# A change to a kernel

A Trainium2 kernel in raw Bass. Each change is traced through the code before it is run; then its result is given, and at the end why.

## The inputs

From the reference program:

~~~python
kernel_name = 'mk_dlrm_tower_d1_rec_r8_4a1598'
~~~

The reference program's inputs, by name, type and shape:

~~~text
r_dense_t: float32 [512, 256]
ids: int32 [512, 26]
tbl_0: float32 [1250, 64]
tbl_1: float32 [125000, 64]
tbl_2: float32 [125000, 64]
tbl_3: float32 [125000, 64]
tbl_4: float32 [1250, 64]
tbl_5: float32 [12500, 64]
tbl_6: float32 [1250, 64]
tbl_7: float32 [1000, 64]
tbl_8: float32 [12500, 64]
tbl_9: float32 [12500, 64]
tbl_10: float32 [1000, 64]
tbl_11: float32 [1000, 64]
tbl_12: float32 [1000, 64]
tbl_13: float32 [12500, 64]
tbl_14: float32 [1000, 64]
tbl_15: float32 [12500, 64]
tbl_16: float32 [12500, 64]
tbl_17: float32 [1250, 64]
tbl_18: float32 [1250, 64]
tbl_19: float32 [1250, 64]
tbl_20: float32 [1000, 64]
tbl_21: float32 [12500, 64]
tbl_22: float32 [1000, 64]
tbl_23: float32 [1250, 64]
tbl_24: float32 [1000, 64]
tbl_25: float32 [1000, 64]
W_top1: float32 [768, 512]
b_top1: float32 [512]
W_top2: float32 [512, 256]
b_top2: float32 [256]
W_top3: float32 [256, 1]
L0_rec_Wd: float32 [128, 256]
L0_rec_gd: float32 [128]
L0_rec_bd: float32 [128]
L0_rec_Ws: float32 [128, 64]
L0_rec_gs: float32 [128]
L0_rec_bs: float32 [128]
L0_rec_Wsi: float32 [32, 26]
L0_rec_gsi: float32 [32]
L0_rec_bsi: float32 [32]
L0_rec_Wl: float32 [512, 528]
L0_rec_gl: float32 [512]
L0_rec_bl: float32 [512]
~~~

## The kernel

This version passes the check below.

~~~python
from contextlib import ExitStack
import concourse.bass as bass
from concourse import mybir
F32 = mybir.dt.float32
F32R = mybir.dt.float32r
BF16 = mybir.dt.bfloat16
I32 = mybir.dt.int32
ALU = mybir.AluOpType
ACT = mybir.ActivationFunctionType
AX_X = mybir.AxisListType.X
P = 128
B = 512
N = 26
D = 64
E = 128
PR = 32
DD = 256
MAXD, DIMS = 512, 384
H1, H2 = 512, 256
EPS = 1e-5
BB = P // PR
R = BB * N
GT = 4
GB = BB * GT
KS = 8
TB = GB * KS
TILES = B // TB
G_LAG, S_LAG, Y_LAG, YN_LAG, Z_LAG = 1, 2, 3, 4, 5
OUTPUTS, NORMALISE, LAYER1, LAYER2, LAYER3 = 14, 18, 18, 22, 23
OUTPUT_PARTS = (0, 1, 9, 18, 27)
LAYER1_PARTS = (0, 2, 8, 14, 20)
ACT_SPREAD = ((8, 0, (0, 1)), (9, 0, (2, 3)), (12, 1, (0, 1)), (13, 1, (2,)))
DVE_SPREAD = ((13, 1, (3,)),)
SPLIT = (11, 14)
LAST_ACT_SPREAD = ((8, 0, (0, 1)), (9, 0, (2, 3)), (12, 1, (0, 1)))
LAST_DVE_SPREAD = ((12, 1, (2, 3)),)
LAST_SPLIT = (10, 13)
FILL = ()
BACK = LAYER3 // KS
STEPS = (TILES - 2) * KS + LAYER3 + 1
QC = 8
YW = PR + 2
NSPLIT = 9
COLS = {}
def _cols():
    at = 0
    for name, width in [("wsi", PR), ("gs", 1), ("gd", 1), ("bd", 1), ("gp", 1), ("bp", 1), ("gq", QC + 1),
                        ("bq", QC), ("gl", 3), ("bl", 3), ("b1", 4), ("b2", 2), ("w3", 2), ("bs", E)]:
        COLS[name] = (at, at + width)
        at += width
    return at
NPAR = _cols()
CC = {}
def _ccols():
    at = 0
    for name, width in [("ident", P), ("centre", P), ("ones", P), ("eps", 1), ("block", BB), ("mp", PR),
                        ("mq", QC * PR), ("split", 6)]:
        CC[name] = (at, at + width)
        at += width
    return at
NCON = _ccols()
def dlrm_program(nc, table, ids, par_d, con_d, ws_d, wd_d, dense_d, wl_d, wx_d, w1_d, w2_d, out):
    with ExitStack() as ctx:
        def sb(name, shape, dt=F32):
            return ctx.enter_context(nc.sbuf_tensor(name, shape, dt))
        def sem(name):
            return ctx.enter_context(nc.semaphore(name))
        par = sb("par", [P, NPAR])
        con = sb("con", [P, NCON])
        idx_all = sb("idx_all", [R, B // BB + 1], I32)
        idx = sb("idx", [R, KS, GT], I32)
        pace = sb("pace", [R, 1], I32)
        ws2 = sb("ws2", [P, P])
        wsc = sb("wsc", [P, P])
        wsg = sb("wsg", [P, P])
        wst = sb("wst", [P, P])
        wst_hi = sb("wst_hi", [P, P], F32R)
        wst_lo = sb("wst_lo", [P, P], F32R)
        gram = sb("gram", [P, P])
        wsic = sb("wsic", [P, PR])
        fold = sb("fold", [R, BB, PR])
        wd = sb("wd", [P, 2, E])
        dense = sb("dense", [P, 2, B])
        wl_raw = sb("wl_raw", [P, QC + 1, MAXD])
        wl_part = sb("wl_part", [P, 2, MAXD])
        wl_last = sb("wl_last", [P, MAXD])
        wl_hi = sb("wl_hi", [P, QC + 1, MAXD], F32R)
        wl_lo = sb("wl_lo", [P, QC + 1, MAXD], F32R)
        w1 = sb("w1", [P, 5, H1])
        w2 = sb("w2", [P, 4, H2])
        bs_row = sb("bs_row", [NSPLIT, E], BF16)
        sw_row = sb("sw_row", [NSPLIT, GB, PR], BF16)
        split_in = sb("split_in", [NSPLIT, E + PR])
        split_rest = sb("split_rest", [NSPLIT, 2, E + PR])
        split_part = sb("split_part", [NSPLIT, 3, E + PR], BF16)
        split_sel = sb("split_sel", [NSPLIT, 2, E + PR])
        mean = sb("mean", [P, 8])
        wl_mean = sb("wl_mean", [P, QC + 1])
        wl_bias = sb("wl_bias", [P, QC + 1])
        wl_pass = sb("wl_pass", [P, MAXD])
        fold_mean = sb("fold_mean", [P, 4])
        gg = sb("gg", [P, QC + 1])
        sel = sb("sel", [P, QC, PR + 1])
        sel2 = sb("sel2", [P, QC, PR])
        xt = sb("xt", [P, B])
        xrow = sb("xrow", [P, 4, E])
        xsq = sb("xsq", [P, E])
        xvar = sb("xvar", [P, 4])
        xstd = sb("xstd", [P, 4])
        xrstd = sb("xrstd", [P, 4])
        emb = sb("emb", [R, KS, GT * D])
        embt = sb("embt", [P, 2, 2 * R])
        prod = sb("prod", [R, GT, D])
        evar = sb("evar", [R, 2, GT])
        estd = sb("estd", [R, 2, GT])
        erstd = sb("erstd", [R, 2, GT])
        embs = sb("embs", [R, 2, GT * D])
        smat = sb("smat", [P, 2, GB * PR], F32R)
        ysq = sb("ysq", [P, GB, PR])
        yvar = sb("yvar", [P, 2, GB])
        ystd = sb("ystd", [P, 2, GB])
        yrstd = sb("yrstd", [P, 2, GB])
        yn = sb("yn", [P, 2, GB, YW])
        zs = sb("zs", [P, B // GB, GT, YW])
        feat = sb("feat", [P, QC + 1, B])
        feat_hi = sb("feat_hi", [P, QC + 1, TB], F32R)
        feat_lo = sb("feat_lo", [P, QC + 1, TB], F32R)
        zsq = sb("zsq", [P, MAXD])
        zvar = sb("zvar", [P, 1])
        zstd = sb("zstd", [P, 1])
        zrstd = sb("zrstd", [P, 1])
        zrow = sb("zrow", [P, 3, P])
        zn = sb("zn", [P, 3, TB])
        h1 = sb("h1", [P, 4, TB])
        h2 = sb("h2", [P, 2, TB])
        y_out = sb("y_out", [1, B])
        def pb(name):
            return ctx.enter_context(nc.psum_tensor(name, [P, 512], F32))
        ps_t, ps_g, ps_s, ps_z, ps_a, ps_b = (pb(f"ps_{n}") for n in "tgszab")
        ps_y = [pb(f"ps_y{n}") for n in range(2)]
        tail_zt = (ps_t, ps_g, ps_s)
        tail_l1 = (ps_y[0], ps_y[1], ps_b, ps_z)
        tail_l2 = (ps_t, ps_g)
        def pv(name, rows=P):
            a, b = COLS[name]
            return par[0:rows, a:b]
        def cv(name, rows=P):
            a, b = CC[name]
            return con[0:rows, a:b]
        ids_in, par_in, con_in, ws_in = sem("ids_in"), sem("par_in"), sem("con_in"), sem("ws_in")
        dense_in, wd_in, wx_in, w1_in, w2_in = sem("dense_in"), sem("wd_in"), sem("wx_in"), sem("w1_in"), sem("w2_in")
        wl_in = [sem(f"wl_in{n}") for n in range(4)]
        emb_in = [sem(f"emb_in{k}") for k in range(KS)]
        out_done = sem("out_done")
        idx_done = sem("idx_done")
        cleared = sem("cleared")
        chain = sem("chain")
        ones_set, table_warm = sem("ones_set"), sem("table_warm")
        wsc_mm, gram_mm, wst_mm, sw_mm = sem("wsc_mm"), sem("gram_mm"), sem("wst_mm"), sem("sw_mm")
        fold_done = sem("fold_done")
        wsic_done, wsc_done, wsg_done = sem("wsic_done"), sem("wsc_done"), sem("wsg_done")
        wd_done, group_weights, rows_done = sem("wd_done"), sem("group_weights"), sem("rows_done")
        x_mm, xvar_done, xstd_done, xrow_done = sem("x_mm"), sem("xvar_done"), sem("xstd_done"), sem("xrow_done")
        xt_mm, xt_done, xsum_mm, xsum_done = sem("xt_mm"), sem("xt_done"), sem("xsum_mm"), sem("xsum_done")
        sel_done, fold_mm, wsum_done, wl_bias_done = sem("sel_done"), sem("fold_mm"), sem("wsum_done"), sem("wl_bias_done")
        fold_mean_done, wl_split = sem("fold_mean_done"), sem("wl_split")
        feat_hi_done, feat_lo_done = sem("feat_hi_done"), sem("feat_lo_done")
        wl_scaled, wl_folded = sem("wl_scaled"), sem("wl_folded")
        t_done, embt_done, quad_done, evar_done = sem("t_done"), sem("embt_done"), sem("quad_done"), sem("evar_done")
        estd_done, embs_done, s_done = sem("estd_done"), sem("embs_done"), sem("s_done")
        smat_hi, smat_lo = sem("smat_hi"), sem("smat_lo")
        y_done, ysq_done, yvar_done, ystd_done = sem("y_done"), sem("ysq_done"), sem("yvar_done"), sem("ystd_done")
        prod_done, erstd_done, yrstd_done, zrstd_done = sem("prod_done"), sem("erstd_done"), sem("yrstd_done"), sem("zrstd_done")
        yn_done, z_done, zs_done = sem("yn_done"), sem("z_done"), sem("zs_done")
        feat_act, feat_dve = sem("feat_act"), sem("feat_dve")
        wl_done, zsq_done, zrow_done, zt_mm = sem("wl_done"), sem("zsq_done"), sem("zrow_done"), sem("zt_mm")
        zstd_done, zn_done, l1_done, h1_done = sem("zstd_done"), sem("zn_done"), sem("l1_done"), sem("h1_done")
        h1_dve, h2_dve = sem("h1_dve"), sem("h2_dve")
        l2_done, h2_done, l3_done, y_ready = sem("l2_done"), sem("h2_done"), sem("l3_done"), sem("y_ready")
        block = ctx.enter_context(nc.Block())
        def wait(eng, s, value):
            if not isinstance(value, int) or value > 0:
                eng.wait_ge(s, value)
        def has(s):
            return not isinstance(s, int) or 0 <= s < TILES * KS
        def at(s, n):
            return isinstance(s, int) and s == n
        def tile_work(i, k, works, last_works=()):
            for pieces, first, end in ((works, 0, TILES - 1), (last_works, TILES - 1, TILES)):
                for offset, work in pieces:
                    t = i - offset // KS
                    if offset % KS == k and (first <= t < end if isinstance(t, int) else first == 0):
                        work(t)
        def spread(eng, copy, t, half, blocks, done):
            wait(eng, zs_done, KS * t + 4 * (half + 1))
            src = zs[:, bass.ds(KS * t + 4 * half, 4), :, :].rearrange("p k r c -> p c (k r)")
            dst = feat[:, :, bass.ds(TB * t + TB // 2 * half, TB // 2)].rearrange("p c (m j) -> p c m j", j=BB)
            for u in blocks:
                n = QC + 1 if u < 2 else QC
                for j in range(BB):
                    last = copy(dst[u * PR:(u + 1) * PR, 0:n, :, j], src[j * PR:(j + 1) * PR, u:u + 4 * (n - 1) + 1:4, :])
            last.then_inc(done, 1)
        def run_steps(eng, step):
            for i in range(BACK):
                for k in range(KS):
                    step(i, k)
            with eng.Fori(BACK, TILES) as i:
                for k in range(KS):
                    step(i, k)
            for s in range(TILES * KS, STEPS):
                step(s // KS, s % KS)
        @block.sync
        def _(sp):
            sp.dma_start(idx_all[:, :], ids).then_inc(ids_in, 16)
            sp.dma_start(ws2[:, :], ws_d).then_inc(ws_in, 16)
            sp.dma_start(con[:, :], con_d).then_inc(con_in, 16)
            sp.dma_start(par[:, :], par_d).then_inc(par_in, 16)
            sp.dma_start(wd[:, :, :], wd_d).then_inc(wd_in, 16)
            for n in range(4):
                if n > 1:
                    sp.wait_ge(emb_in[n - 2], 16 * GT)
                if n == 2:
                    sp.dma_start(dense[:, :, :], dense_d).then_inc(dense_in, 16)
                sp.dma_start(wl_raw[:, 2 * n:2 * n + 2, :], wl_d[:, 2 * n:2 * n + 2, :]).then_inc(wl_in[n], 16)
            sp.wait_ge(cleared, 2)
            sp.dma_start(wl_raw[0:PR, QC, :], wx_d).then_inc(wx_in, 16)
            for n in range(2):
                sp.wait_ge(emb_in[2 + n], 16 * GT)
                cs = slice(3 * n, 3 + 2 * n)
                sp.dma_start(w1[:, cs, :], w1_d[:, cs, :]).then_inc(w1_in, 16)
            sp.wait_ge(emb_in[4], 16 * GT)
            sp.dma_start(w2[:, :, :], w2_d).then_inc(w2_in, 16)
            sp.wait_ge(y_ready, TILES)
            sp.dma_start(out, y_out[0:1, :]).then_inc(out_done, 16)
            sp.wait_ge(out_done, 16)
        @block.gpsimd
        def _(pool):
            nc.gpsimd.memset(gram[:, :], 0.0).then_inc(cleared, 1)
            nc.gpsimd.memset(wl_raw[:, QC, :], 0.0).then_inc(cleared, 1)
            nc.gpsimd.memset(feat[:, QC, :], 0.0).then_inc(cleared, 1)
            nc.gpsimd.memset(wl_last[:, :], 0.0).then_inc(cleared, 1)
            pool.wait_ge(ids_in, 16)
            base = idx_all[:, B // BB:B // BB + 1]
            def gather_tile(i):
                for k in range(KS):
                    if k % 4 == 0:
                        wait(pool, embs_done, KS * i - KS + k + 4)
                        nc.gpsimd.tensor_tensor(idx[:, k:k + 4, :].rearrange("p k t -> p (k t)"),
                                                idx_all[:, bass.ds(KS * GT * i + k * GT, 4 * GT)],
                                                base.to_broadcast([R, 4 * GT]), ALU.add).then_inc(idx_done, 1)
                        pool.wait_ge(idx_done, 2 * i + k // 4 + 1)
                        nc.gpsimd.tensor_tensor(pace[:, :], base, base, ALU.add)
                    for t in range(GT):
                        nc.gpsimd.indirect_dma_start(
                            emb[:, k, t * D:(t + 1) * D], None, table,
                            bass.IndirectOffsetOnAxis(ap=idx[:, k, t:t + 1], axis=0)
                        ).then_inc(emb_in[k], 16)
            gather_tile(0)
            with pool.Fori(1, TILES) as i:
                gather_tile(i)
        @block.tensor
        def _(pe):
            mm = nc.tensor.matmul
            pe.wait_ge(con_in, 16)
            pe.wait_ge(ws_in, 16)
            mm(ps_t[:, 0:P], cv("centre"), ws2[:, :], start=True, stop=True).then_inc(wsc_mm, 1)
            pe.wait_ge(wsc_done, 1)
            mm(ps_g[:, 0:P], wsc[:, :], wsc[:, :], start=True, stop=True).then_inc(gram_mm, 1)
            pe.wait_ge(wsg_done, 1)
            nc.tensor.transpose(ps_s[:, 0:P], wsg[:, :], cv("ident")).then_inc(wst_mm, 1)
            pe.wait_ge(wsic_done, 1)
            mm(ps_z[0:NSPLIT, 0:PR], con[0:N, CC["ones"][0]:CC["ones"][0] + NSPLIT], wsic[0:N, :],
               start=True, stop=True).then_inc(sw_mm, 1)
            def x_project():
                pe.wait_ge(wd_done, 1)
                pe.wait_ge(dense_in, 16)
                for m in range(4):
                    for c in range(2):
                        last = mm(ps_a[:, m * E:(m + 1) * E], dense[:, c, m * P:(m + 1) * P], wd[:, c, :],
                                  start=c == 0, stop=c == 1)
                last.then_inc(x_mm, 1)
            def x_transpose():
                pe.wait_ge(xrow_done, 1)
                for m in range(4):
                    last = nc.tensor.transpose(ps_b[:, m * P:(m + 1) * P], xrow[:, m, :], cv("ident"))
                last.then_inc(xt_mm, 1)
            def x_sum():
                pe.wait_ge(xt_done, 1)
                mm(ps_b[0:1, :], con[:, CC["ones"][0]:CC["ones"][0] + 1], xt[:, :], start=True, stop=True).then_inc(xsum_mm, 1)
            def fold_bsi(chunks):
                if chunks[0] == 0:
                    pe.wait_ge(sel_done, 1)
                pe.wait_ge(wl_in[chunks[0] // 2], 16)
                for c in chunks:
                    last = mm(ps_a[0:PR + 1, :], sel[:, c, :], wl_raw[:, c, :], start=c == 0, stop=c == QC - 1)
                if c == QC - 1:
                    last.then_inc(fold_mm, 1)
                    pe.wait_ge(xsum_done, 1)
                    pe.wait_ge(wx_in, 16)
                    mm(ps_b[0:1, :], par[0:PR, COLS["bp"][0]:COLS["bp"][1]], wl_raw[0:PR, QC, :],
                       start=True, stop=True).then_inc(fold_mm, 1)
            first_steps = {1: x_project, 2: x_transpose, 3: lambda: (x_sum(), fold_bsi((0, 1))),
                           **{3 + n: (lambda n=n: fold_bsi((2 * n, 2 * n + 1))) for n in range(1, 4)}}
            products = [(w, feat_hi, c) for c in range(QC + 1) for w in (wl_hi, wl_lo)]
            low_from = len(products)
            products += [(wl_hi, feat_lo, c) for c in range(QC + 1)]
            def outputs(t, part):
                if part == 0:
                    pe.wait_ge(feat_hi_done, 2 * t + 2)
                    pe.wait_ge(wl_folded, 1)
                    wait(pe, zn_done, t)
                for n in range(OUTPUT_PARTS[part], OUTPUT_PARTS[part + 1]):
                    w, f, c = products[n]
                    if n < low_from:
                        pe.wait_ge(wl_split, c + 1)
                    if n == low_from:
                        pe.wait_ge(feat_lo_done, 2 * t + 2)
                    last = mm(ps_a[:, :], f[:, c, :], w[:, c, :], start=n == 0, stop=n == len(products) - 1)
                if part == 3:
                    last.then_inc(wl_done, 1)
            def z_transpose(t):
                pe.wait_ge(zrow_done, t + 1)
                for c in range(3):
                    last = nc.tensor.transpose(ps_a[:, c * TB:(c + 1) * TB], zrow[:, c, :], cv("ident"))
                last.then_inc(zt_mm, 1)
            layer1_products = [(o, c) for o in range(4) for c in (3, 4, 0, 1, 2)]
            def layer1(t, part):
                if part == 0:
                    pe.wait_ge(w1_in, 32)
                    wait(pe, y_ready, t)
                for n in range(LAYER1_PARTS[part], LAYER1_PARTS[part + 1]):
                    o, c = layer1_products[n]
                    if n == 2:
                        pe.wait_ge(zn_done, t + 1)
                    rhs = zn[:, c, :] if c < 3 else dense[:, c - 3, bass.ds(TB * t, TB)]
                    last = mm(ps_b[:, o * TB:(o + 1) * TB], w1[:, c, o * P:(o + 1) * P], rhs, start=c == 3, stop=c == 2)
                if part == 3:
                    last.then_inc(l1_done, 1)
            def layer2(t):
                pe.wait_ge(h1_done, t + 1)
                pe.wait_ge(w2_in, 16)
                for o in range(2):
                    for c in range(4):
                        last = mm(ps_b[:, o * TB:(o + 1) * TB], w2[:, c, o * P:(o + 1) * P], h1[:, c, :],
                                  start=c == 0, stop=c == 3)
                last.then_inc(l2_done, 1)
            def layer3(t):
                pe.wait_ge(h2_done, t + 1)
                for c in range(2):
                    last = mm(ps_b[0:1, 2 * TB:3 * TB], par[:, COLS["w3"][0] + c:COLS["w3"][0] + c + 1], h2[:, c, :],
                              start=c == 0, stop=c == 1)
                last.then_inc(l3_done, 1)
            def step(i, k):
                s = KS * i + k
                if has(s):
                    wait(pe, embt_done, s)
                    for n in range(FILL[s] if isinstance(s, int) and s < len(FILL) else 0):
                        mm(ps_t[:, 2 * P:3 * P], cv("ident"), cv("ident"), start=True, stop=True)
                    pe.wait_ge(emb_in[k], 16 * GT * i + 16 * GT)
                    for h in range(2):
                        last = nc.tensor.transpose(ps_t[:, h * R:(h + 1) * R], emb[:, k, h * P:(h + 1) * P],
                                                   con[0:R, CC["ident"][0]:CC["ident"][0] + R])
                    last.then_inc(t_done, 1)
                g, slot = s - G_LAG, (k - G_LAG) % 2
                if has(g):
                    if at(g, 0):
                        pe.wait_ge(group_weights, 1)
                    pe.wait_ge(embt_done, g + 1)
                    wait(pe, prod_done, g)
                    for h in range(2):
                        last = mm(ps_g[0:R, h * P:(h + 1) * P], embt[:, slot, h * R:(h + 1) * R], gram[:, :],
                                  start=True, stop=True)
                    last.then_inc(quad_done, 1)
                g, slot = s - S_LAG, (k - S_LAG) % 2
                if has(g):
                    if at(g, 0):
                        pe.wait_ge(fold_done, 1)
                    pe.wait_ge(embs_done, g + 1)
                    wait(pe, smat_lo, g)
                    for h in range(2):
                        last = mm(ps_s[:, h * P:(h + 1) * P], embs[:, slot, h * P:(h + 1) * P],
                                  fold[:, :, :], start=True, stop=True)
                    last.then_inc(s_done, 1)
                g, slot = s - Y_LAG, (k - Y_LAG) % 2
                if has(g):
                    if at(g, 0):
                        pe.wait_ge(rows_done, 1)
                    pe.wait_ge(smat_lo, g + 1)
                    wait(pe, yn_done, g - 1)
                    mm(ps_y[slot][:, :], bs_row[:, :], sw_row[:, :, :], start=True, stop=False)
                    mm(ps_y[slot][:, :], wst_hi[:, :], smat[:, slot, :], start=False, stop=False)
                    mm(ps_y[slot][:, :], wst_lo[:, :], smat[:, slot, :], start=False, stop=True).then_inc(y_done, 1)
                g, slot = s - Z_LAG, (k - Z_LAG) % 2
                if has(g):
                    pe.wait_ge(yn_done, g + 1)
                    wait(pe, zs_done, g)
                    for b in range(GB):
                        j, r = b % BB, b // BB
                        last = mm(ps_z[j * PR:(j + 1) * PR, r * YW:(r + 1) * YW], yn[:, slot, b, 0:PR], yn[:, slot, b, :],
                                  start=True, stop=True)
                    last.then_inc(z_done, 1)
                tile_work(i, k, ((LAYER2, layer2),))
                parts = [(OUTPUTS + n, lambda t, n=n: outputs(t, n)) for n in range(4)]
                tile_work(i, k, parts, parts)
                tile_work(i, k, [(NORMALISE, z_transpose)] + [(LAYER1 + n, lambda t, n=n: layer1(t, n)) for n in range(4)]
                          + [(LAYER3, layer3)])
                if isinstance(s, int) and s in first_steps:
                    first_steps[s]()
            run_steps(pe, step)
            def last_tile():
                t = TILES - 1
                def dense_part(o):
                    for c in (3, 4):
                        mm(tail_l1[o][:, 0:TB], w1[:, c, o * P:(o + 1) * P], dense[:, c - 3, TB * t:TB * (t + 1)],
                           start=c == 3, stop=False)
                for part in range(STEPS - OUTPUTS - t * KS, 4):
                    outputs(t, part)
                pe.wait_ge(y_ready, t)
                for o in range(4):
                    dense_part(o)
                for c in range(3):
                    pe.wait_ge(zrow_done, t + c + 1)
                    nc.tensor.transpose(tail_zt[c][:, 0:TB], zrow[:, c, :], cv("ident")).then_inc(zt_mm, 1)
                for c in range(3):
                    pe.wait_ge(zn_done, t + c + 1)
                    for o in range(4):
                        last = mm(tail_l1[o][:, 0:TB], w1[:, c, o * P:(o + 1) * P], zn[:, c, :], start=False, stop=c == 2)
                        if c == 2:
                            last.then_inc(l1_done, 1)
                for c in range(4):
                    if c % 2:
                        pe.wait_ge(h1_dve, (c + 1) // 2)
                    else:
                        pe.wait_ge(h1_done, t + c // 2 + 1)
                    for o in range(2):
                        last = mm(tail_l2[o][:, 0:TB], w2[:, c, o * P:(o + 1) * P], h1[:, c, :], start=c == 0, stop=c == 3)
                        if c == 3:
                            last.then_inc(l2_done, 1)
                pe.wait_ge(h2_done, t + 1)
                pe.wait_ge(h2_dve, 1)
                for c in range(2):
                    last = mm(ps_a[0:1, 0:TB], par[:, COLS["w3"][0] + c:COLS["w3"][0] + c + 1], h2[:, c, :],
                              start=c == 0, stop=c == 1)
                last.then_inc(l3_done, 1)
            last_tile()
        @block.scalar
        def _(act):
            def eps(rows):
                return con[0:rows, CC["eps"][0]:CC["eps"][1]]
            act.wait_ge(ones_set, 1)
            nc.scalar.activation(xstd[:, 0:1], yn[:, 0, 0, PR + 1:PR + 2], ACT.Sqrt).then_inc(table_warm, 1)
            def x_variance():
                act.wait_ge(x_mm, 1)
                for m in range(4):
                    nc.scalar.activation(xsq[:, :], ps_a[:, m * E:(m + 1) * E], ACT.Square,
                                         accum_out=xvar[:, m:m + 1]).then_inc(xvar_done, 1)
                    act.wait_ge(xvar_done, m + 1)
                act.wait_ge(table_warm, 1)
                nc.scalar.activation(xstd[:, :], xvar[:, :], ACT.Sqrt, bias=eps(P), scale=1.0 / E).then_inc(xstd_done, 1)
            def x_affine():
                act.wait_ge(xt_mm, 1)
                nc.scalar.activation(xt[:, :], ps_b[:, :], ACT.Identity, bias=pv("bd"), scale=pv("gd")).then_inc(xt_done, 1)
            def wl_sums(chunks):
                for c in chunks:
                    if c == QC:
                        act.wait_ge(wx_in, 16)
                    else:
                        act.wait_ge(wl_in[c // 2], 16)
                    wait(act, wsum_done, c)
                    nc.scalar.activation(wl_pass[:, :], wl_raw[:, c, :], ACT.Copy, accum_out=wl_mean[:, c:c + 1]).then_inc(wsum_done, 1)
            def folded_weights():
                act.wait_ge(fold_mean_done, 1)
                act.wait_ge(cleared, 4)
                nc.scalar.activation(wl_last[PR:2 * PR, :], ps_a[0:PR, :], ACT.Identity, bias=fold_mean[0:PR, 2:3], scale=pv("gp", PR))
                nc.scalar.activation(wl_last[2 * PR:2 * PR + 1, :], ps_a[PR:PR + 1, :], ACT.Identity, bias=fold_mean[PR:PR + 1, 2:3])
                nc.scalar.activation(wl_last[3 * PR:3 * PR + 1, :], ps_b[0:1, :], ACT.Identity,
                                     bias=fold_mean[0:1, 3:4]).then_inc(wl_folded, 1)
            def wl_scale(chunks):
                act.wait_ge(wl_bias_done, 1)
                act.wait_ge(cleared, 4)
                for c in chunks:
                    rows, part = (P, wl_part[:, c % 2, :]) if c < QC else (PR, wl_last[0:PR, :])
                    wait(act, wl_split, c - 1 if c < QC else 0)
                    for dst in (part, wl_hi[0:rows, c, :]) if c < QC else (part,):
                        nc.scalar.activation(dst, wl_raw[0:rows, c, :], ACT.Identity,
                                             bias=wl_bias[0:rows, c:c + 1], scale=gg[0:rows, c:c + 1]).then_inc(wl_scaled, 1)
                    if c == QC:
                        act.wait_ge(wl_scaled, 2 * QC + 1)
                        act.wait_ge(wl_folded, 1)
                        nc.scalar.activation(wl_hi[:, c, :], wl_last[:, :], ACT.Copy).then_inc(wl_scaled, 1)
            wl_sums((0, 1, 2, 3))
            first_steps = {0: lambda: wl_sums((4, 5)), 1: lambda: (x_variance(), wl_sums((6,))),
                           2: lambda: (x_affine(), wl_sums((7, 8))), 8: folded_weights,
                           **{s: (lambda c=c: wl_scale((c,))) for c, s in enumerate((3, 4, 5, 6, 7, 11, 12, 14, 15))}}
            def copy(dst, src):
                return nc.scalar.activation(dst, src, ACT.Copy)
            def wait_features(t, half):
                last = isinstance(t, int) and t == TILES - 1
                act.wait_ge(feat_act, len(ACT_SPREAD) * t + (len(LAST_ACT_SPREAD) if half and last else 2 * (half + 1)))
                if half:
                    act.wait_ge(feat_dve, len(DVE_SPREAD) * (t + 1))
                wait(act, wl_done, t)
                act.wait_ge(xsum_done, 1)
            def feat_high(t, half):
                rows = bass.ds(TB * t + TB // 2 * half, TB // 2)
                nc.scalar.activation(feat_hi[:, :, half * TB // 2:(half + 1) * TB // 2], feat[:, :, rows], ACT.Copy).then_inc(feat_hi_done, 1)
            def deviation(t):
                act.wait_ge(wl_done, t + 1)
                nc.scalar.activation(zsq[:, :], ps_a[:, :], ACT.Square, accum_out=zvar[:, :]).then_inc(zsq_done, 1)
                act.wait_ge(zsq_done, t + 1)
                nc.scalar.activation(zstd[:, :], zvar[:, :], ACT.Sqrt, bias=eps(P), scale=1.0 / MAXD).then_inc(zstd_done, 1)
            def normalise(t):
                act.wait_ge(zrstd_done, t + 1)
                nc.scalar.activation(zrow[:, :, :], ps_a[:, 0:DIMS], ACT.Copy, scale=zrstd[:, 0:1]).then_inc(zrow_done, 1)
            def affine_z(c, src):
                gl, bl = COLS["gl"][0] + c, COLS["bl"][0] + c
                return nc.scalar.activation(zn[:, c, :], src, ACT.Identity, bias=par[:, bl:bl + 1], scale=par[:, gl:gl + 1])
            def take_transposed(t):
                act.wait_ge(zt_mm, t + 1)
                for c in range(3):
                    last = affine_z(c, ps_a[:, c * TB:(c + 1) * TB])
                last.then_inc(zn_done, 1)
            def relu1(t):
                act.wait_ge(l1_done, t + 1)
                for o in range(4):
                    last = nc.scalar.activation(h1[:, o, :], ps_b[:, o * TB:(o + 1) * TB], ACT.Relu, bias=par[:, COLS["b1"][0] + o:COLS["b1"][0] + o + 1])
                last.then_inc(h1_done, 1)
            def relu2(t):
                act.wait_ge(l2_done, t + 1)
                for o in range(2):
                    last = nc.scalar.activation(h2[:, o, :], ps_b[:, o * TB:(o + 1) * TB], ACT.Relu,
                                                bias=par[:, COLS["b2"][0] + o:COLS["b2"][0] + o + 1])
                last.then_inc(h2_done, 1)
            def result(t):
                act.wait_ge(l3_done, t + 1)
                nc.scalar.activation(y_out[0:1, bass.ds(TB * t, TB)], ps_b[0:1, 2 * TB:3 * TB], ACT.Copy).then_inc(y_ready, 1)
            def step(i, k):
                s = KS * i + k
                if has(s):
                    act.wait_ge(t_done, s + 1)
                    wait(act, quad_done, s - 1)
                    nc.scalar.activation(embt[:, k % 2, :], ps_t[:, 0:2 * R], ACT.Copy).then_inc(embt_done, 1)
                tile_work(i, k, ((NORMALISE, deviation),))
                tile_work(i, k, *([(offset, lambda t, half=half: wait_features(t, half)) for half, offset in enumerate(steps)]
                                  for steps in (SPLIT, LAST_SPLIT)))
                g, slot = s - YN_LAG, (k - YN_LAG) % 2
                if has(g):
                    act.wait_ge(yvar_done, g + 1)
                    nc.scalar.activation(ystd[:, slot, :], yvar[:, slot, :], ACT.Sqrt, bias=eps(P), scale=1.0 / PR).then_inc(ystd_done, 1)
                tile_work(i, k, *([(offset, lambda t, half=half: feat_high(t, half)) for half, offset in enumerate(steps)]
                                  for steps in (SPLIT, LAST_SPLIT)))
                g, slot = s - S_LAG, (k - S_LAG) % 2
                if has(g):
                    act.wait_ge(s_done, g + 1)
                    wait(act, y_done, g - 1)
                    for h in range(2):
                        nc.scalar.activation(smat[0:D, slot, h * 2 * P:(h + 1) * 2 * P], ps_s[h * D:(h + 1) * D, 0:2 * P],
                                             ACT.Copy).then_inc(smat_hi, 1)
                g, slot = s - G_LAG, (k - G_LAG) % 2
                if has(g):
                    act.wait_ge(evar_done, g + 1)
                    nc.scalar.activation(estd[:, slot, :], evar[:, slot, :], ACT.Sqrt, bias=eps(R), scale=1.0 / E).then_inc(estd_done, 1)
                g, slot = s - Y_LAG, (k - Y_LAG) % 2
                if has(g):
                    act.wait_ge(y_done, g + 1)
                    wait(act, yvar_done, g)
                    nc.scalar.activation(ysq[:, :, :], ps_y[slot][:, :], ACT.Square).then_inc(ysq_done, 1)
                tile_work(i, k, ((NORMALISE, normalise), (LAYER3, relu2)))
                g = s - Z_LAG
                if has(g):
                    act.wait_ge(z_done, g + 1)
                    nc.scalar.activation(zs[:, bass.ds(g, 1), :, :], ps_z[:, 0:GT * YW], ACT.Copy).then_inc(zs_done, 1)
                tile_work(i, k, ((NORMALISE, take_transposed), (LAYER1 + 3, relu1), (LAYER3, result)))
                tile_work(i, k, *([(offset, lambda t, half=half, us=us: spread(act, copy, t, half, us, feat_act))
                                   for offset, half, us in steps] for steps in (ACT_SPREAD, LAST_ACT_SPREAD)))
                if isinstance(s, int) and s in first_steps:
                    first_steps[s]()
            run_steps(act, step)
            def last_tile():
                t = TILES - 1
                deviation(t)
                for c in range(3):
                    act.wait_ge(zt_mm, t + c + 1)
                    affine_z(c, tail_zt[c][:, 0:TB]).then_inc(zn_done, 1)
                for o in (0, 2):
                    act.wait_ge(l1_done, t + o + 1)
                    nc.scalar.activation(h1[:, o, :], tail_l1[o][:, 0:TB], ACT.Relu, bias=par[:, COLS["b1"][0] + o:COLS["b1"][0] + o + 1]).then_inc(h1_done, 1)
                act.wait_ge(l2_done, t + 1)
                nc.scalar.activation(h2[:, 0, :], tail_l2[0][:, 0:TB], ACT.Relu,
                                     bias=par[:, COLS["b2"][0]:COLS["b2"][0] + 1]).then_inc(h2_done, 1)
                act.wait_ge(l3_done, t + 1)
                nc.scalar.activation(y_out[0:1, TB * t:TB * (t + 1)], ps_a[0:1, 0:TB], ACT.Copy).then_inc(y_ready, 1)
            last_tile()
        @block.vector
        def _(dve):
            v = nc.vector
            links = [0]
            def link(ins):
                links[0] += 1
                ins.then_inc(chain, 1)
                dve.wait_ge(chain, links[0])
            v.memset(yn[:, :, :, PR + 1], 1.0).then_inc(ones_set, 1)
            dve.wait_ge(par_in, 16)
            dve.wait_ge(wsc_mm, 1)
            v.tensor_copy(wsc[:, :], ps_t[:, 0:P]).then_inc(wsc_done, 1)
            v.tensor_scalar(wsg[:, :], ps_t[:, 0:P], pv("gs"), None, ALU.mult).then_inc(wsg_done, 1)
            link(v.reduce_sum(mean[:, 0:1], pv("wsi"), AX_X))
            link(v.tensor_scalar(mean[:, 1:2], mean[:, 0:1], 1.0 / PR, None, ALU.mult))
            v.tensor_scalar(wsic[:, :], pv("wsi"), mean[:, 1:2], None, ALU.subtract).then_inc(wsic_done, 1)
            dve.wait_ge(gram_mm, 1)
            dve.wait_ge(cleared, 1)
            for h in range(2):
                last = v.tensor_copy(gram[h * D:(h + 1) * D, h * D:(h + 1) * D], ps_g[h * D:(h + 1) * D, h * D:(h + 1) * D])
            last.then_inc(group_weights, 1)
            dve.wait_ge(wsic_done, 1)
            dve.wait_ge(con_in, 16)
            v.tensor_tensor(fold[:, :, :], wsic[0:R, :].unsqueeze(1).to_broadcast([R, BB, PR]),
                            cv("block", R).unsqueeze(2).to_broadcast([R, BB, PR]), ALU.mult).then_inc(fold_done, 1)
            dve.wait_ge(wd_in, 16)
            link(v.reduce_sum(mean[:, 2:4], wd[:, :, :], AX_X))
            link(v.tensor_scalar(mean[:, 4:6], mean[:, 2:4], 1.0 / E, None, ALU.mult))
            for c in range(2):
                last = v.tensor_scalar(wd[:, c, :], wd[:, c, :], mean[:, 4 + c:5 + c], None, ALU.subtract)
            last.then_inc(wd_done, 1)
            dve.wait_ge(wst_mm, 1)
            link(v.tensor_copy(wst_hi[:, :], ps_s[:, 0:P]))
            v.tensor_tensor(wst_lo[:, :], ps_s[:, 0:P], wst_hi[:, :].bitcast(F32), ALU.subtract)
            v.tensor_copy(split_in[:, 0:E], pv("bs", NSPLIT))
            dve.wait_ge(sw_mm, 1)
            link(v.tensor_copy(split_in[:, E:E + PR], ps_z[0:NSPLIT, 0:PR]))
            link(v.tensor_copy(split_part[:, 0, :], split_in[:, :]))
            link(v.tensor_tensor(split_rest[:, 0, :], split_in[:, :], split_part[:, 0, :], ALU.subtract))
            link(v.tensor_copy(split_part[:, 1, :], split_rest[:, 0, :]))
            link(v.tensor_tensor(split_rest[:, 1, :], split_rest[:, 0, :], split_part[:, 1, :], ALU.subtract))
            link(v.tensor_copy(split_part[:, 2, :], split_rest[:, 1, :]))
            mask = cv("split", NSPLIT)
            sides = ((slice(0, E), 0), (slice(E, E + PR), 3))
            for cols_, m in sides:
                last = v.tensor_scalar(split_sel[:, 0, cols_], split_part[:, 0, cols_], mask[:, m:m + 1], None, ALU.mult)
            link(last)
            for n in range(2):
                for cols_, m in sides:
                    last = v.scalar_tensor_tensor(split_sel[:, 1 - n, cols_], split_part[:, 1 + n, cols_],
                                                  mask[:, m + 1 + n:m + 2 + n], split_sel[:, n, cols_], ALU.mult, ALU.add)
                link(last)
            v.tensor_copy(bs_row[:, :], split_sel[:, 0, 0:E])
            v.tensor_copy(sw_row[:, :, :], split_sel[:, 0, E:E + PR].unsqueeze(1).to_broadcast([NSPLIT, GB, PR])).then_inc(rows_done, 1)
            def x_normalise():
                dve.wait_ge(xstd_done, 1)
                link(v.reciprocal(xrstd[:, :], xstd[:, :]))
                v.tensor_tensor(xrow[:, :, :], ps_a[:, :].rearrange("p (m e) -> p m e", e=E),
                                xrstd[:, :].unsqueeze(2).to_broadcast([P, 4, E]), ALU.mult).then_inc(xrow_done, 1)
            def select():
                mp = cv("mp").unsqueeze(1).to_broadcast([P, QC, PR])
                mq = cv("mq").rearrange("p (c m) -> p c m", c=QC)
                bq = pv("bq")
                v.tensor_scalar(gg[:, :], pv("gq"), pv("gp"), None, ALU.mult)
                v.tensor_scalar(sel[:, :, PR], bq, pv("bp"), float(E), ALU.mult, ALU.mult)
                v.tensor_tensor(sel2[:, :, :], mp, bq.unsqueeze(2).to_broadcast([P, QC, PR]), ALU.mult)
                link(v.tensor_scalar(sel[:, :, 0:PR], mq, pv("bp"), None, ALU.mult))
                v.tensor_tensor(sel[:, :, 0:PR], sel[:, :, 0:PR], sel2[:, :, :], ALU.add).then_inc(sel_done, 1)
            def sum_feature():
                dve.wait_ge(xsum_mm, 1)
                dve.wait_ge(cleared, 3)
                v.memset(feat[2 * PR:2 * PR + 1, QC, :], 1.0)
                v.tensor_copy(feat[3 * PR:3 * PR + 1, QC, :], ps_b[0:1, :]).then_inc(xsum_done, 1)
            def wl_biases():
                dve.wait_ge(wsum_done, QC + 1)
                link(v.tensor_tensor(wl_bias[:, :], wl_mean[:, :], gg[:, :], ALU.mult))
                v.tensor_scalar(wl_bias[:, :], wl_bias[:, :], -1.0 / MAXD, None, ALU.mult).then_inc(wl_bias_done, 1)
            def fold_means():
                dve.wait_ge(fold_mm, 2)
                v.reduce_sum(fold_mean[0:PR + 1, 0:1], ps_a[0:PR + 1, :], AX_X)
                link(v.reduce_sum(fold_mean[0:1, 1:2], ps_b[0:1, :], AX_X))
                v.tensor_scalar(fold_mean[0:PR, 2:3], fold_mean[0:PR, 0:1], pv("gp", PR), -1.0 / MAXD, ALU.mult, ALU.mult)
                v.tensor_scalar(fold_mean[PR:PR + 1, 2:3], fold_mean[PR:PR + 1, 0:1], -1.0 / MAXD, None, ALU.mult)
                v.tensor_scalar(fold_mean[0:1, 3:4], fold_mean[0:1, 1:2], -1.0 / MAXD, None, ALU.mult).then_inc(fold_mean_done, 1)
            def wl_low(c):
                dve.wait_ge(wl_scaled, 2 * c + 2)
                part = wl_part[:, c % 2, :] if c < QC else wl_last[:, :]
                v.tensor_tensor(wl_lo[:, c, :], part, wl_hi[:, c, :].bitcast(F32), ALU.subtract).then_inc(wl_split, 1)
            first_steps = {1: x_normalise, 2: lambda: (select(), wl_biases()), 4: lambda: (sum_feature(), wl_low(0)),
                           5: lambda: wl_low(1), 6: lambda: wl_low(2), 7: fold_means, 8: lambda: wl_low(3), 9: lambda: wl_low(4),
                           12: lambda: wl_low(5), 14: lambda: wl_low(6), 15: lambda: (wl_low(7), wl_low(8))}
            def feat_low(t, half):
                dve.wait_ge(feat_hi_done, 2 * t + half + 1)
                part = slice(half * TB // 2, (half + 1) * TB // 2)
                rows = bass.ds(TB * t + TB // 2 * half, TB // 2)
                v.tensor_tensor(feat_lo[:, :, part], feat[:, :, rows], feat_hi[:, :, part].bitcast(F32),
                                ALU.subtract).then_inc(feat_lo_done, 1)
            def invert_deviation(t):
                dve.wait_ge(zstd_done, t + 1)
                v.reciprocal(zrstd[:, :], zstd[:, :]).then_inc(zrstd_done, 1)
            def step(i, k):
                s = KS * i + k
                g, slot, ring = s - G_LAG, (k - G_LAG) % 2, (k - G_LAG) % KS
                rows = emb[:, ring, :].rearrange("p (t d) -> p t d", d=D)
                if has(g):
                    dve.wait_ge(quad_done, g + 1)
                    v.tensor_tensor(prod[:, :, :], ps_g[0:R, 0:GT * D].rearrange("p (t d) -> p t d", d=D), rows, ALU.mult).then_inc(prod_done, 1)
                    dve.wait_ge(prod_done, g + 1)
                    v.reduce_sum(evar[:, slot, :], prod[:, :, :], AX_X).then_inc(evar_done, 1)
                tile_work(i, k, ((NORMALISE, invert_deviation),))
                g, slot = s - YN_LAG, (k - YN_LAG) % 2
                if has(g):
                    dve.wait_ge(ystd_done, g + 1)
                    wait(dve, z_done, g - 1)
                    v.reciprocal(yrstd[:, slot, :], ystd[:, slot, :]).then_inc(yrstd_done, 1)
                    if at(g, 0):
                        dve.wait_ge(xt_done, 1)
                    v.tensor_copy(yn[:, slot, :, PR], xt[:, bass.ds(GB * g, GB)])
                    dve.wait_ge(yrstd_done, g + 1)
                    v.tensor_tensor(yn[:, slot, :, 0:PR], ps_y[slot][:, :].rearrange("p (g q) -> p g q", q=PR),
                                    yrstd[:, slot, :].unsqueeze(2).to_broadcast([P, GB, PR]), ALU.mult).then_inc(yn_done, 1)
                g, slot = s - S_LAG, (k - S_LAG) % 2
                if has(g):
                    for h in range(2):
                        dve.wait_ge(smat_hi, 2 * g + h + 1)
                        part = smat[:, slot, h * 2 * P:(h + 1) * 2 * P]
                        last = v.tensor_tensor(part[D:2 * D, :], ps_s[h * D:(h + 1) * D, 0:2 * P], part[0:D, :].bitcast(F32), ALU.subtract)
                    last.then_inc(smat_lo, 1)
                tile_work(i, k, *([(offset, lambda t, half=half: feat_low(t, half)) for half, offset in enumerate(steps)]
                                  for steps in (SPLIT, LAST_SPLIT)))
                g, slot = s - G_LAG, (k - G_LAG) % 2
                if has(g):
                    dve.wait_ge(estd_done, g + 1)
                    v.reciprocal(erstd[:, slot, :], estd[:, slot, :]).then_inc(erstd_done, 1)
                    dve.wait_ge(erstd_done, g + 1)
                    wait(dve, s_done, g - 1)
                    v.tensor_tensor(embs[:, slot, :].rearrange("p (t d) -> p t d", d=D), rows,
                                    erstd[:, slot, :].unsqueeze(2).to_broadcast([R, GT, D]), ALU.mult).then_inc(embs_done, 1)
                g, slot = s - Y_LAG, (k - Y_LAG) % 2
                if has(g):
                    dve.wait_ge(ysq_done, g + 1)
                    v.reduce_sum(yvar[:, slot, :], ysq[:, :, :], AX_X).then_inc(yvar_done, 1)
                tile_work(i, k, *([(offset, lambda t, half=half, us=us: spread(dve, v.tensor_copy, t, half, us, feat_dve))
                                   for offset, half, us in steps] for steps in (DVE_SPREAD, LAST_DVE_SPREAD)))
                if isinstance(s, int) and s in first_steps:
                    first_steps[s]()
            run_steps(dve, step)
            def last_tile():
                t = TILES - 1
                invert_deviation(t)
                dve.wait_ge(zrstd_done, t + 1)
                for c in range(3):
                    v.tensor_scalar(zrow[:, c, :], ps_a[:, c * P:(c + 1) * P], zrstd[:, :], None, ALU.mult).then_inc(zrow_done, 1)
                for o in (1, 3):
                    dve.wait_ge(l1_done, t + o + 1)
                    v.tensor_scalar(h1[:, o, :], tail_l1[o][:, 0:TB], par[:, COLS["b1"][0] + o:COLS["b1"][0] + o + 1], 0.0, ALU.add, ALU.max).then_inc(h1_dve, 1)
                dve.wait_ge(l2_done, t + 2)
                v.tensor_scalar(h2[:, 1, :], tail_l2[1][:, 0:TB], par[:, COLS["b2"][0] + 1:COLS["b2"][0] + 2], 0.0,
                                ALU.add, ALU.max).then_inc(h2_dve, 1)
            last_tile()
def kernel(**inputs):
    import numpy as np
    import concourse.bacc as bacc
    from concourse.bass_utils import run_bass_kernel_spmd as run
    a = {n: np.asarray(x) for n, x in inputs.items()}
    tables = [a[f"tbl_{n}"] for n in range(N)]
    starts = np.concatenate([[0], np.cumsum([t.shape[0] for t in tables])[:-1]]).astype(np.int32)
    def cols(x, n):
        return x.reshape(n, P).T
    par = np.zeros((P, NPAR), np.float32)
    def put(name, x):
        c0, c1 = COLS[name]
        par[:x.shape[0], c0:c1] = x
    gsi, bsi = a["L0_rec_gsi"], a["L0_rec_bsi"]
    put("wsi", np.tile(a["L0_rec_Wsi"].T, (BB, 1)))
    put("gs", cols(a["L0_rec_gs"], 1))
    put("gd", cols(a["L0_rec_gd"], 1))
    put("bd", cols(a["L0_rec_bd"], 1))
    put("gp", np.tile(gsi, 4)[:, None])
    put("bp", np.tile(bsi, 4)[:, None])
    put("gq", np.concatenate([np.repeat(gsi.reshape(QC, 4).T, PR, axis=0), np.ones((P, 1), np.float32)], axis=1))
    put("bq", np.repeat(bsi.reshape(QC, 4).T, PR, axis=0))
    put("gl", cols(a["L0_rec_gl"][:DIMS], 3))
    put("bl", cols(a["L0_rec_bl"][:DIMS], 3))
    put("b1", cols(a["b_top1"], 4))
    put("b2", cols(a["b_top2"], 2))
    put("w3", cols(a["W_top3"][:, 0], 2))
    put("bs", np.tile(a["L0_rec_bs"], (NSPLIT, 1)))
    con = np.zeros((P, NCON), np.float32)
    rows = np.arange(P)
    def const(name, x):
        c0, c1 = CC[name]
        con[:x.shape[0], c0:c1] = x
    const("ident", np.eye(P))
    const("centre", np.eye(P) - 1.0 / E)
    const("ones", np.ones((P, P)))
    const("eps", np.full((P, 1), EPS))
    const("block", rows[:R, None] // N == np.arange(BB))
    const("mp", rows[:, None] % PR == np.arange(PR))
    const("mq", (rows[:, None, None] // PR + 4 * np.arange(QC)[:, None] == np.arange(PR)).reshape(P, -1))
    const("split", np.concatenate([rows[:NSPLIT, None] // 3 == np.arange(3), rows[:NSPLIT, None] % 3 == np.arange(3)], 1))
    wl = np.zeros((4, PR, QC, MAXD), np.float32)
    wlt = a["L0_rec_Wl"].T
    for p in range(PR):
        for q in range(p):
            wl[q % 4, p, q // 4] = wlt[(p + 1) * p // 2 + q + 1]
    wx = wlt[[(p + 1) * p // 2 for p in range(PR)]]
    w1 = a["W_top1"]
    arrays = {
        "table": np.concatenate(tables, axis=0),
        "ids": np.concatenate([a["ids"].reshape(B // GB, 2, 2, R).transpose(3, 0, 2, 1).reshape(R, B // BB),
                               np.tile(starts, BB)[:, None]], axis=1),
        "par": par,
        "con": con,
        "ws": np.concatenate([a["L0_rec_Ws"]] * 2, axis=1),
        "wd": a["L0_rec_Wd"].T.reshape(2, P, E).transpose(1, 0, 2),
        "dense": a["r_dense_t"].T.reshape(2, P, B).transpose(1, 0, 2),
        "wl": wl.reshape(P, QC, MAXD),
        "wx": wx,
        "w1": np.concatenate([w1[:DIMS], w1[MAXD:]]).reshape(5, P, H1).transpose(1, 0, 2),
        "w2": a["W_top2"].reshape(4, P, H2).transpose(1, 0, 2),
    }
    arrays = {n: np.ascontiguousarray(x) for n, x in arrays.items()}
    nc = bacc.Bacc("TRN2", target_bir_lowering=False, num_devices=1)
    args = [nc.dram_tensor(f"in_{n}", x.shape, mybir.dt.from_np(x.dtype), kind="ExternalInput").ap() for n, x in arrays.items()]
    out = nc.dram_tensor("out", (1, B), F32, kind="ExternalOutput").ap()
    dlrm_program(nc, *args, out)
    r = run(nc, [{f"in_{n}": x for n, x in arrays.items()}], core_ids=[0])
    return r.results[0]["out"].reshape(B, 1)
~~~

## The check

Each version is built for the chip and then run in the instruction-level simulator with its race detector on. The run must end, and the outputs must be finite and agree with the reference within bounds. A version can fail by a data race, a semaphore race, a deadlock, NaN or inf, wrong values, a read of memory that it has not written, or a refusal by the build. The simulator fills memory that was never written with NaN and refuses most reads of bytes that still belong to an earlier tile.

## Change 1, to the kernel above

~~~diff
--- before.py
+++ after.py
@@ -490,7 +490,7 @@
                         nc.scalar.activation(wl_hi[:, c, :], wl_last[:, :], ACT.Copy).then_inc(wl_scaled, 1)
             wl_sums((0, 1, 2, 3))
             first_steps = {0: lambda: wl_sums((4, 5)), 1: lambda: (x_variance(), wl_sums((6,))),
-                           2: lambda: (x_affine(), wl_sums((7, 8))), 8: folded_weights,
+                           2: lambda: (x_affine(), wl_sums((7, 8))), 10: folded_weights,
                            **{s: (lambda c=c: wl_scale((c,))) for c, s in enumerate((3, 4, 5, 6, 7, 11, 12, 14, 15))}}
             def copy(dst, src):
                 return nc.scalar.activation(dst, src, ACT.Copy)
@@ -556,6 +556,7 @@
                     for h in range(2):
                         nc.scalar.activation(smat[0:D, slot, h * 2 * P:(h + 1) * 2 * P], ps_s[h * D:(h + 1) * D, 0:2 * P],
                                              ACT.Copy).then_inc(smat_hi, 1)
+                tile_work(i, k, ((NORMALISE, normalise),))
                 g, slot = s - G_LAG, (k - G_LAG) % 2
                 if has(g):
                     act.wait_ge(evar_done, g + 1)
@@ -565,7 +566,7 @@
                     act.wait_ge(y_done, g + 1)
                     wait(act, yvar_done, g)
                     nc.scalar.activation(ysq[:, :, :], ps_y[slot][:, :], ACT.Square).then_inc(ysq_done, 1)
-                tile_work(i, k, ((NORMALISE, normalise), (LAYER3, relu2)))
+                tile_work(i, k, ((LAYER3, relu2),))
                 g = s - Z_LAG
                 if has(g):
                     act.wait_ge(z_done, g + 1)
@@ -698,9 +699,10 @@
                 if has(g):
                     dve.wait_ge(quad_done, g + 1)
                     v.tensor_tensor(prod[:, :, :], ps_g[0:R, 0:GT * D].rearrange("p (t d) -> p t d", d=D), rows, ALU.mult).then_inc(prod_done, 1)
+                tile_work(i, k, ((NORMALISE, invert_deviation),))
+                if has(g):
                     dve.wait_ge(prod_done, g + 1)
                     v.reduce_sum(evar[:, slot, :], prod[:, :, :], AX_X).then_inc(evar_done, 1)
-                tile_work(i, k, ((NORMALISE, invert_deviation),))
                 g, slot = s - YN_LAG, (k - YN_LAG) % 2
                 if has(g):
                     dve.wait_ge(ystd_done, g + 1)
~~~

### Trace

1. The diff, hunk by hunk.
- ACT `first_steps`: `folded_weights` moves from key 8 to key 10. It reads `ps_a`, `ps_b[0:1]` and `fold_mean`, writes `wl_last` rows 32-64 and 96, and increments `wl_folded`.
- ACT `step`: `normalise` now stands after the `smat` copies and before `estd`. It waits `zrstd_done`, reads `ps_a` and `zrstd`, writes `zrow`, increments `zrow_done`.
- ACT `step`: it leaves its old place; `relu2` stays there.
- DVE `step`: `invert_deviation` moves from after `reduce_sum(evar…)` to between `prod` and that reduce. `if has(g)` is split in two.

2. Key 10: does it collide with another key? `wl_scale` takes 3, 4, 5, 6, 7, 11, 12, 14, 15, so nothing is overwritten. `BACK` = 23//8 = 2, so steps 0-15 are static integers and step 10 is reached.

3. Can `ps_a` or `ps_b` be overwritten before the later read? After the `fold_mm` matmuls (PE step 6), the next writer of `ps_a` is `outputs(0, 0)` at PE step 14, which executes `pe.wait_ge(wl_folded, 1)` first. `ps_b` is next written by `layer1` at step 18, later on the PE queue and so behind the same wait. `wl_folded` rises on the third activation, and the Trainium skill describes ScalarE's queue as strict FIFO. The late read is covered.

4. Who needs `wl_last` in between? `wl_scale((8,))` at step 15 writes rows 0-31, waits `wl_folded` 1, then copies the whole of `wl_last` to `wl_hi`. DVE `wl_low(8)` waits `wl_scaled` 18. Both come after step 10. The first `wl_folded` wait on PE is at step 14, and ACT steps 11-13 need nothing from it, so no cycle arises.

5. Did ACT steps 8-10 lean on waits inside `folded_weights`? Those are `fold_mean_done` 1 and `cleared` 4. The spread at step 8 writes `feat[…, QC, …]`, which Pool clears; it already ran before `folded_weights` in step 8, and `wl_scale` at step 3 executes `act.wait_ge(cleared, 4)`. The spread at step 9 uses u = 2, 3 with n = `QC`, and does not touch the last chunk. `feat_high` at step 11 still waits `xsum_done`. Nothing loses its order.

6. Deadlock around the exchange at s = 18 (t = 0). ACT: `embt`, `deviation` (waits `wl_done` 1, raises `zstd_done` to 1), `ystd`, `smat`, `normalise` (waits `zrstd_done` 1). DVE: `quad_done` 18, `prod`, then `dve.wait_ge(zstd_done, 1)`.
- `wl_done` 1 comes from PE step 17, part 3. Its waits include `feat_lo_done` 2 (DVE step 14), `smat_lo` 15 (g = 14, DVE step 16) and `yn_done` 13 (g = 12, DVE step 16). None needs DVE step 18.
- ACT before `normalise`: `yvar_done` 15 (g = 14, DVE step 17); `s_done` 17 (PE step 18, needing `embs_done` 17 from DVE step 17); `y_done` 15 (PE step 17).
- DVE before the inversion: `quad_done` 18 from PE step 18, which waits `embt_done` 18 from ACT step 17 and `prod_done` 17 from DVE step 17.
No arrow points to a DVE instruction after the inversion, so `normalise` gets its value. `estd` then waits `evar_done` 18, which DVE supplies right after the inversion. The wait graph is acyclic.

7. Does the split `if has(g)` keep its variables? `tile_work` is a function with its own locals, so `g`, `slot` and `rows` survive. The reduce still follows `dve.wait_ge(prod_done, g + 1)`. On the static tail, s = 34: g = 33 is outside 32, both halves are skipped, and the inversion for t = 2 is emitted alone. In `Fori(2, 4)`, t = i - 2 as before.

8. Reuse of the single buffers at t + 1. `zrstd`: the next reciprocal waits `zstd_done` t + 2, raised by ACT after its `normalise(t)`. `zstd`: `deviation(t+1)` follows `normalise(t)`, which waited `zrstd_done`. `zrow`: `take_transposed(t)` waited `zt_mm` t + 1 before the next `normalise`. Tail: `invert_deviation(3)` waits `zstd_done` 4, behind the same ACT order.

9. Bank conflict on `ps_a` at the new place? PE `z_transpose` waits `zrow_done` and `outputs(t+1)` waits `zn_done`; DVE does not read `ps_a` inside the steady steps. ACT holds the bank alone.

10. ACT neighbours: `smat`, `zrow`, `estd` use disjoint tiles, and each later block recomputes `g, slot`. `smat_hi` still precedes `normalise`, so DVE's S block is fed.

11. All edges remain closed. The riskiest access is the delayed `folded_weights` read of `ps_a`, closed by `pe.wait_ge(wl_folded, 1)`. The moved DVE wait is met by ACT work standing ahead of every dependency on it. The forecast is a pass.

Verdict before the run: it passes the check (chance of passing: 95 in 100).

### Result

The version passed the check.

## Why change 1 passed

A near version deadlocked:

~~~text
DeadlockException: Deadlock detected!
simulate(): machine quiescent with 13 timeline(s) still parked — deadlock:
  Core 0: ACT waits for DVE, DVE waits for ACT.
  The program has branches, so an instruction said to be still to come may never run.
  Core 0: ACT is stuck at I-2559 (Activation, kernel.py:514): zrstd_done (Sem172) is 2 and must be >= 3. DVE I-3455 (Reciprocal, kernel.py:694) would add 1, but comes 14 instructions after I-3436, where DVE is stuck.
  Core 0: DVE is stuck at I-3436 (TensorReduce, kernel.py:736): ysq_done (Sem166) is 31 and must be >= 32. ACT I-2562 (Activation, kernel.py:568) would add 1, but comes 2 instructions after I-2559, where ACT is stuck.
[cut]
~~~

From that version to this one:

~~~diff
--- before.py
+++ after.py
@@ -700,5 +700,6 @@
                     dve.wait_ge(quad_done, g + 1)
                     v.tensor_tensor(prod[:, :, :], ps_g[0:R, 0:GT * D].rearrange("p (t d) -> p t d", d=D), rows, ALU.mult).then_inc(prod_done, 1)
-                    tile_work(i, k, ((NORMALISE, invert_deviation),))
+                tile_work(i, k, ((NORMALISE, invert_deviation),))
+                if has(g):
                     dve.wait_ge(prod_done, g + 1)
                     v.reduce_sum(evar[:, slot, :], prod[:, :, :], AX_X).then_inc(evar_done, 1)
~~~

The weak spot is the tail step s = 34. There `NORMALISE` = 18 gives t = 2, while the G-stage index is g = 33. `has(g)` accepts only values below `TILES * KS` = 32, and s is a plain integer here, so the G block is left out when the program is generated.

The dedented `tile_work(i, k, ((NORMALISE, invert_deviation),))` stands outside that guard, so the reciprocal for t = 2 is still emitted and raises `zrstd_done` to 3. A second `if has(g):` keeps only the `evar` reduce conditional.

The near version had the call inside `if has(g)`. Its inversions for t = 0 and 1 (s = 18 and 26) lie in the `Fori`, where `has` returns true for a non-integer; the one for s = 34 vanished. Hence "zrstd_done (Sem172) is 2 and must be >= 3".

The only remaining reciprocal that raises `zrstd_done`, I-3455, belongs to `last_tile`. DVE cannot reach it: it waits for `ysq_done` 32, and ACT's square for g = 31 stands behind `normalise`.

In the passing order, ACT work ahead of `normalise` needs no DVE instruction after the inversion, so the wait is met. The rule comes from the code; the message confirms it.

On a chip. No chip run of this version is shown, and a pass in the simulator leaves that open.

The trace in hindsight. The forecast was right. Step 7 decided it: at s = 34, "both halves are skipped, and the inversion for t = 2 is emitted alone", exactly what the near version lacked. Step 6 traces s = 18 only; its values recount correctly (`yvar_done` 15, `s_done` 17, `y_done` 15, `quad_done` 18), and step 7 supplies the tail. The pass settles, for the simulator, the doubts over the delayed `folded_weights` read and the exchange between ACT and DVE. The closing ranked the `ps_a` read as riskiest; the near run shows that the guard around the inversion was the more fragile place.

To carry over. When work for one pipeline stage is moved beside another stage's `if has(g)` block, check the static tail steps: the moved call must not inherit a guard whose index runs out earlier, or its semaphore increment disappears.
